# A change to a kernel

A Trainium2 kernel in raw Bass. Each change is traced through the code before it is run; then its result is given, and at the end why.

## The inputs

From the reference program:

~~~python
kernel_name = 'mk_gnn_preln_d4_gnn_r64_d5b215'
~~~

The reference program's inputs, by name, type and shape:

~~~text
x: float32 [100000, 64]
src: int32 [50000]
dst: int32 [50000]
edge_attr_32: float32 [50000, 32]
edge_weight: float32 [50000]
L0_gnn_ln_gamma: float32 [64]
L0_gnn_ln_beta: float32 [64]
L0_gnn_cheb_w: float32 [3, 64, 64]
L0_gnn_cheb_b: float32 [64]
L0_gnn_gat_w: float32 [64, 256]
L0_gnn_att_src: float32 [4, 64]
L0_gnn_att_dst: float32 [4, 64]
L0_gnn_gat_b: float32 [64]
L1_gnn_W1n: float32 [64, 128]
L1_gnn_b1n: float32 [128]
L1_gnn_W2n: float32 [128, 64]
L1_gnn_b2n: float32 [64]
L1_gnn_W1e: float32 [32, 64]
L1_gnn_b1e: float32 [64]
L1_gnn_W2e: float32 [64, 64]
L1_gnn_b2e: float32 [64]
L1_gnn_res_w: float32 [1]
L1_gnn_dp_scale: float32 [1]
L1_gnn_gamma: float32 [64]
L1_gnn_beta: float32 [64]
L2_gnn_W: float32 [64, 64]
L2_gnn_b: float32 [64]
L3_gnn_W: float32 [64, 128]
L3_gnn_b: float32 [64]
L3_gnn_gamma: float32 [64]
L3_gnn_beta: float32 [64]
~~~

## The kernel

This version passes the check below. Parts that the changes do not touch are left out, as marked.

~~~python
from contextlib import ExitStack
import concourse.bass as bass
from concourse import mybir
ALU = mybir.AluOpType
ACT = mybir.ActivationFunctionType
F32 = mybir.dt.float32
I32 = mybir.dt.int32
BF16 = mybir.dt.bfloat16
F16 = mybir.dt.float16
U8 = mybir.dt.uint8
AX_X = mybir.AxisListType.X
P = 128
C = 64
S = 8
G_ROWS = P * S
HALF = G_ROWS // 2
EDGES, NODES = 50000, 100000
GROUPS = -(-EDGES // G_ROWS)
EP = GROUPS * G_ROWS
NODE_GROUPS = -(-NODES // G_ROWS)
NP_ = NODE_GROUPS * G_ROWS
# ... lines 22 to 30 stand in the diff
PARTS = 3
CHUNK = EP // P
ALPHAS = 2 * HEADS + 1
EXCHANGES = (HEADS, HEADS, HEADS, HEADS + 1, HEADS)
BN_STEPS = 10
ODD_EVEN = (16 * ((GROUPS + 1) // 2), 16 * (GROUPS // 2))
RING = 4
HOT_RING = 16
FIRST_TILES = 96
def of_slot(r, n):
    return (n - r + RING - 1) // RING
def take_turns(stages):
    due = [(0, k, gen) for k, gen in enumerate(stages)]
    while due:
        due.sort(key=lambda x: x[:2])
        t, k, gen = due.pop(0)
        nxt = next(gen, None)
        if nxt is not None:
            assert nxt >= t, (nxt, t)
            due.append((nxt, k, gen))
def ring_loop(eng, n, *lags, lead=0, ring=RING):
    k_max = max(len(lags) + 1, lead)
    assert n > k_max + ring
    def step(group_of):
        started = []
        for k, stages in enumerate(lags):
            at = group_of(k)
            if at is not None:
                started += [s for s in (f(*at) for f in stages) if s is not None]
        take_turns(started)
    def fixed(s):
        def at(k):
            g = s - k
            return (g // ring, g % ring, g) if 0 <= g < n else None
        step(at)
    for s in range(k_max):
        fixed(s)
    turns = (n - k_max) // ring
    with eng.Fori(0, turns) as i:
        for q in range(ring):
            def at(k):
                off = k_max + q - k
                return i + off // ring, off % ring, i * ring + off
            step(at)
    for s in range(k_max + ring * turns, n + len(lags) - 1):
        fixed(s)
def hold(eng, sem, value):
    if not (isinstance(value, int) and value < 1):
        eng.wait_ge(sem, value)
        eng.sem_inc(HELD[0], 1)
def after(eng, sem, value):
    if not (isinstance(value, int) and value < 1):
        eng.wait_ge(sem, value)
def of_group(x, g):
    return x[:, bass.ds(g, 1)].rearrange("p a s -> p (a s)")
def half_turns(i, r):
    return i * 2 + r // 2
HELD = [None]
class Norm:
    def __init__(self, sem, t, name, per=1, small=None):
        self.per = per
        self.step, self.centred, self.squared, self.varied, self.rooted = (
            sem(f"{name}_{n}") for n in ("dve_step", "centred", "squared", "variance", "rooted"))
        self.xc, self.sq = t(name + "_xc", [P, S, C])[:], t(name + "_sq", [P, S, C])[:]
        self.sum, self.var, self.sd, self.rstd = (t(f"{name}_{n}", [P, S])[:] for n in ("sum", "var", "sd", "rstd"))
        if small is not None:
            self.sum, self.rstd = small[:, 0:S], small[:, S:2 * S]
    def dve(self, nc, dve, g, k, x, t=0):
        n = g * self.per + k
        yield t
        nc.vector.reduce_sum(self.sum, x, AX_X).then_inc(self.step, 1)
        yield t + 2
        dve.wait_ge(self.step, n * 3 + 1)
        nc.vector.scalar_tensor_tensor(out=self.xc, in0=spread(self.sum), scalar=-1.0 / C, in1=x, op0=ALU.mult,
                                       op1=ALU.add).then_inc(self.centred, 1)
        yield t + 4
        dve.wait_ge(self.squared, n + 1)
        nc.vector.reduce_sum(self.var, self.sq, AX_X).then_inc(self.step, 1)
        yield t + 5
        dve.wait_ge(self.step, n * 3 + 2)
        nc.vector.tensor_scalar(self.var, self.var, 1.0 / C, EPS, ALU.mult, ALU.add).then_inc(self.varied, 1)
        yield t + 7
        dve.wait_ge(self.rooted, n + 1)
# ... lines 114 to 116 left out
    def act(self, nc, act, g, k, t=0):
# ... lines 118 to 123 left out
        nc.scalar.activation(self.sd, self.var, ACT.Sqrt).then_inc(self.rooted, 1)
class NormScaled:
    def __init__(self, sem, t, name):
        self.step, self.centred, self.squared, self.varied, self.rooted, self.scaled = (
            sem(f"{name}_{n}") for n in ("dve_step", "centred", "squared", "variance", "rooted", "scaled"))
        self.xc, self.sq = t(name + "_xc", [P, 2, S, C])[:], t(name + "_sq", [P, S, C])[:]
        self.sum, self.var, self.sd, self.rstd = (t(f"{name}_{n}", [P, S])[:] for n in ("sum", "var", "sd", "rstd"))
    def dve(self, nc, dve, g, r, x, t=0):
# ... lines 132 to 145 left out
        dve.wait_ge(self.rooted, g + 1)
        nc.vector.reciprocal(self.rstd, self.sd).then_inc(self.step, 1)
    def act(self, nc, act, g, r, out, func, freed, t=0):
# ... lines 149 to 153 left out
        nc.scalar.activation(self.sd, self.var, ACT.Sqrt).then_inc(self.rooted, 1)
# ... lines 155 to 160 left out
class NormTwice:
    def __init__(self, sem, t, name, small=None):
        self.summed, self.step, self.centred, self.relu, self.squared, self.varied, self.rooted = (
            sem(f"{name}_{n}") for n in ("summed", "dve_step", "centred", "relu", "squared", "variance", "rooted"))
# ... lines 165 to 180 left out
    def scale(self, nc, dve, g, ticks=(5, 7, 8, 9, 11, 12)):
# ... lines 182 to 198 left out
        dve.wait_ge(self.rooted, g + 1)
# ... lines 200 to 210 left out
    def root(self, nc, act, g, tick=10):
        yield tick
        act.wait_ge(self.varied, g + 1)
        nc.scalar.activation(self.sd, self.var, ACT.Sqrt).then_inc(self.rooted, 1)
# ... lines 215 to 223 left out
def transpose_pairs(nc, out, rows, W):
    flat = rows.rearrange("p s c -> p (s c)")
    for n in range(S // 2):
        last = nc.tensor.transpose(out[:, P * n:P * n + P], flat[:, P * n:P * n + P], W.ident[:])
    return last
def transpose_back(nc, out, columns, W):
    for n in range(S):
        last = nc.tensor.transpose(out[:, C * n:C * n + C], columns[:, slot_cols(n)], W.ident[0:C, 0:C])
# ... lines 232 to 234 left out
        last = nc.tensor.matmul(out[:, HALF * h:HALF * h + HALF], weights[:, h], paired, start=True, stop=True)
# ... lines 236 to 241 left out
def sum_transposed(nc, out, parts, W, n):
    k = parts[0].shape[0]
    for q in range(n):
        at = slice(P * q, P * q + P) if n < S else slot_cols(q)
        for j in (0, 1):
            last = nc.tensor.matmul(out[:, k * q:k * q + k], parts[j][:, at], W.ident[0:k, 0:k],
# ... lines 248 to 251 left out
def spread(v, c=C):
    return v.unsqueeze(2).to_broadcast([P, S, c])
def along(v):
    return v.unsqueeze(1).to_broadcast([P, S, C])
class Bufs:
    pass
def build(nc, A, out):
    ctx = ExitStack()
    with ctx:
# ... lines 261 to 268 left out
        bank = lambda n, k=1: ps[:, 512 * n:512 * (n + k)]
        D = Bufs()
        D.xd, D.hs = (dram("d_" + name, (EP, C)) for name in ("xd", "hs"))
        D.sums1 = dram("d_sums1", (EP, C + 1))
        D.h, D.x1 = (dram("d_" + name, (EP + NP_, C)) for name in ("h", "x1"))
        D.x23 = dram("d_x23", (2 * EP + NP_, C))
        D.hd, D.x1d, D.x2d, D.x3d = D.h[0:EP], D.x1[0:EP], D.x23[0:EP], D.x23[EP + NP_:2 * EP + NP_]
        D.h_lone, D.x1_lone, D.x2_lone = (a[EP:EP + NP_] for a in (D.h, D.x1, D.x23))
        D.ext = dram("d_ext", (NP_, C + 2))
        D.dinv, D.pos = dram("d_dinv", (NP_, 1)), dram("d_pos", (NP_, 1), I32)
        D.ls, D.ls2 = (dram("d_" + name, (GROUPS, P, S), I32) for name in ("ls", "ls2"))
        D.same = dram("d_same", (1, EP), U8)
        D.final_idx = dram("d_final_idx", (GROUPS, P, S), I32)
        D.et = dram("d_et", (C, EP))
        D.pd = dram("d_pd", (C, EP))
        D.hh = dram("d_hh", (C, EP))
        D.att_s = dram("d_att_s", (HEADS, EP))
        D.att_d = dram("d_att_d", (2 * HEADS, EP))
        D.alpha = dram("d_alpha", (ALPHAS, EP))
        grp = lambda a: a.rearrange("(g p s) c -> g p s c", p=P, s=S)
        cols = lambda a: a.rearrange("f (g e) -> g f e", e=G_ROWS)
        W = Bufs()
        W.ident = sb("ident", [P, P])
        W.w02 = sb("w02", [P, P])
        W.w1 = sb("w1", [C, C])
        W.w2x2 = sb("w2x2", [C, C])
        W.gmean = sb("gmean", [P, P])
        W.gatw = sb("gatw", [P, 2, C])
        W.att = sb("att", [C, 2, HEADS])
        W.att_half = sb("att_half", [P, 2, HEADS])
        W.w1n = sb("w1n", [P, 2, P])
        W.w2n = sb("w2n", [P, C])
        W.w1e = sb("w1e", [2 * EDIM, P])
        W.w2e = sb("w2e", [P, P])
        W.l2w = sb("l2w", [P, 2, C])
        W.l3b = sb("l3b", [P, 2, C])
        W.l3ab = sb("l3ab", [P, 2, C])
        W.vecs = sb("vecs", [P, 16])
        VEC = ("cheb_b", "gat_b", "b1n", "b1e", "ln_gamma", "ln_beta", "b2n", "b2e", "dp", "res", "l2b",
               "l3b", "bn_gamma", "bn_beta")
        W.slanted = sb("slanted", [P, 2, 4])
# ... lines 310 to 312 left out
        W.rows = sb("rowvecs", [P, 4, C])
        W.idsE = sb("idsE", [P, 2 * GROUPS, S], I32)
        srcE, dstE = W.idsE[:, 0:GROUPS], W.idsE[:, GROUPS:2 * GROUPS]
        W.countE = sb("countE", [P, GROUPS, S])
        lastE = sb("lastE", [P, GROUPS, S])
        W.finE = sb("finE", [P, GROUPS, S], I32)
        W.posE = sb("posE", [P, GROUPS, S], I32)
        ewE = sb("ewE", [P, GROUPS, S])
        wE = sb("wE", [P, GROUPS, S])
        W.wdE = sb("wdE", [P, GROUPS, S])
        W.loneE = sb("loneE", [P, GROUPS, S], I32)
# ... lines 324 to 333 left out
        W.col, W.ewE, W.wE, W.same, W.lastE = col, ewE, wE, same, lastE
        W.cm, W.w02c, W.cm0, W.cm1, W.gamma1 = (sb(n, [P, P]) for n in ("cm", "w02c", "cm0", "cm1", "gamma1"))
        W.b2e_dp = sb("b2e_dp", [P, 1])
        W.base_b, W.base_slanted = sb("base_b", [P, 1]), sb("base_slanted", [P, 2])
        W.cm0b, W.w1cb, W.w2cb = (sb(n, [C + 1, C]) for n in ("cm0b", "w1cb", "w2cb"))
        W.ones_row, W.beta_rows = sb("ones_row", [1, P]), sb("beta_rows", [1, 2, P // C * 4, C])
        phase(degrees, W, D, bank, srcE, dstE, ewE)
        phase(fold_norms, W, D, bank)
        phase(lone_nodes, W, D, bank)
        phase(first_propagation, W, D, bank)
        phase(second_propagation, W, D, bank)
        with ExitStack() as kept:
            def sm(name, shape):
                return kept.enter_context(nc.sbuf_tensor("sm_" + name, shape, F32))
            M = Bufs()
            M.prev, M.nxt, M.last, M.fm, M.rm, M.gate, M.ones = (
                sm(n, [P, CHUNK]) for n in ("prev", "next", "last", "fm", "rm", "gate", "ones"))
            M.ad = sm("ad", [P, 2 * HEADS, CHUNK])
            M.back, M.own = (sm(n, [P, HEADS, CHUNK]) for n in ("back", "own"))
            phase(attention_sources, W, D, bank, M)
            phase(attention_weights, W, D, bank, M)
        phase(attention_sums, W, D, bank)
        phase(gated_messages, W, D, bank)
        phase(relu_messages, W, D, bank, out)
        stats = sb("bn_stats", [C, 2 * GROUPS * 6])
        phase(edge_convolution, W, D, bank, stats)
        phase(finish_rows, W, D, bank, out, stats)
def load_weights(sp, A, W, parts, loaded):
    col = W.col
    gw2, chw, attb, l3a = parts
    n = [0]
    def ld(o, i):
        n[0] += 16
        sp.dma_start(o, i).then_inc(loaded, 16)
    for h in (0, 1):
        lanes = slice(C * h, C * h + C)
        ld(gw2[lanes], A["L0_gnn_gat_w"].rearrange("k (h f) -> k h f", h=HEADS))
        ld(chw[lanes], A["L0_gnn_cheb_w"].rearrange("k i o -> i k o"))
        ld(W.w1n[lanes, h, :], A["L1_gnn_W1n"])
        ld(W.l2w[lanes, h, :], A["L2_gnn_W"])
        ld(W.l3b[lanes, h, :], A["l3_wt"][C:2 * C, :])
        ld(l3a[lanes], A["l3_wt"][0:C, :])
        for name, key in (("ln_gamma", "L0_gnn_ln_gamma"), ("ln_beta", "L0_gnn_ln_beta"),
                          ("cheb_b", "L0_gnn_cheb_b"), ("gat_b", "L0_gnn_gat_b"),
                          ("b2n", "L1_gnn_b2n"), ("b1e", "L1_gnn_b1e"), ("b2e", "L1_gnn_b2e"),
                          ("l2b", "L2_gnn_b"), ("l3b", "L3_gnn_b"),
                          ("bn_gamma", "L3_gnn_gamma"), ("bn_beta", "L3_gnn_beta")):
            ld(col[name][lanes], A[key].rearrange("(c a) -> c a", a=1))
    ld(col["b1n"], A["L1_gnn_b1n"].rearrange("(c a) -> c a", a=1))
    ld(col["dp"], A["L1_gnn_dp_scale"].rearrange("(c a) -> c a", a=1).to_broadcast([P, 1]))
    ld(col["res"], A["L1_gnn_res_w"].rearrange("(c a) -> c a", a=1).to_broadcast([P, 1]))
    ld(W.w1[:], A["L0_gnn_cheb_w"][1])
    ld(W.w2x2[:], A["L0_gnn_cheb_w"][2])
    for q in (0, 1):
        ld(W.gatw[C * q:C * q + C], A["L0_gnn_gat_w"].rearrange("k (a b f) -> b k a f", a=2, b=2)[q])
    for q, key in enumerate(("L0_gnn_att_src", "L0_gnn_att_dst")):
        ld(attb[:, q], A[key].unsqueeze(0).to_broadcast([C, HEADS, C]))
    ld(W.w2n[:], A["L1_gnn_W2n"])
    for h in (0, 1):
        ld(W.w1e[EDIM * h:EDIM * h + EDIM, C * h:C * h + C], A["L1_gnn_W1e"])
        ld(W.w2e[C * h:C * h + C, C * h:C * h + C], A["L1_gnn_W2e"])
    for q, key in enumerate(("L0_gnn_ln_gamma", "L0_gnn_ln_beta", "L1_gnn_gamma", "L1_gnn_beta")):
        ld(W.rows[:, q], A[key].unsqueeze(0).to_broadcast([P, C]))
    return n[0]
def degrees(nc, A, sem, W, D, bank, srcE, dstE, ewE):
    ctx = ExitStack()
    with ctx:
        t = lambda n, sh, dt=F32: ctx.enter_context(nc.sbuf_tensor(n, sh, dt))
        gw2 = t("gw2", [P, HEADS, C])
        chw = t("chw", [P, 3, C])
        attb = t("attb", [C, 2, HEADS, C])
        prod = t("attprod", [C, 2, HEADS, C])
        l3a = t("l3a", [P, C])
        dnE = t("dnE", [P, GROUPS, S], I32)
        idx0 = t("finidx", [P, GROUPS, S])
        line = t("dst_by_line", [P, 2, CHUNK], I32)
        alike = t("alike", [P, CHUNK], U8)
        hiS, loS, rem = (t(n, [P, GROUPS, S]) for n in ("hiS", "loS", "rem"))
        tmpI = t("tmpI", [P, GROUPS, S], I32)
        part = t("part", [P, GROUPS, S])
        vals = t("vals", [P, GROUPS, S, PARTS], BF16)
        iota_i = t("iota_i", [P, LO], I32)
        iota_hi = t("iota_hi", [P, P], BF16)
        iota_lo = t("iota_lo", [P, LO], F16)
# ... lines 418 to 434 stand in the diff
        with nc.Block() as block:
            @block.sync
            def _(sp):
                sp.dma_start(srcE, A["src_part"]).then_inc(src_in, 16)
                sp.dma_start(ewE[:], A["ew_part"]).then_inc(src_in, 16)
                sp.dma_start(dstE, A["dst_part"]).then_inc(dst_in, 16)
                sp.dma_start(dnE[:], A["next_part"]).then_inc(dst_in, 16)
                for q in (0, 1):
                    sp.dma_start(line[:, q], A["dst_line"][:, q:q + EP].rearrange("a (p n) -> p (a n)", p=P)
                                 ).then_inc(line_in, 16)
                sp.wait_ge(filled, 1)
                sp.dma_start(D.pos.rearrange("(p e) a -> p (e a)", p=P), nowhere[:]).then_inc(places_set, 16)
                sp.wait_ge(cleared, 1)
                loads.append(load_weights(sp, A, W, (gw2, chw, attb, l3a), weights_in))
                sp.wait_ge(alike_done, 1)
                sp.dma_start(D.same.rearrange("a (p n) -> p (a n)", p=P), alike[:]).then_inc(line_st, 16)
                sp.wait_ge(fin_done, 1)
# ... lines 452 to 459 stand in the diff
            @block.gpsimd
            def _(pool):
                nc.gpsimd.iota(iota_i[:], pattern=[[1, LO]], base=0, channel_multiplier=0)
                nc.gpsimd.memset(zero[:], 0.0).then_inc(iotas, 1)
                nc.gpsimd.memset(nowhere[:], int(NOWHERE)).then_inc(filled, 1)
                nc.gpsimd.iota(W.posE[:], pattern=[[G_ROWS, GROUPS], [1, S]], base=0, channel_multiplier=S
                               ).then_inc(pos_ready, 1)
                for x in (W.w02, W.w1e, W.w2e, W.gmean, W.w1n, W.l2w, W.l3b, W.l3ab, W.att_half, W.vecs):
                    last = nc.gpsimd.memset(x[:], 0.0)
                last.then_inc(cleared, 1)
                nc.gpsimd.memset(W.ident[:], 0.0).then_inc(cleared, 1)
                pool.wait_ge(cleared, 2)
                nc.gpsimd.affine_select(out=W.ident[:], in_=W.ident[:], compare_op=ALU.not_equal, fill=1.0,
                                        base=0, pattern=[[-1, P]], channel_multiplier=1).then_inc(cleared, 1)
                pool.wait_ge(places_set, 16)
                def scatter(i, r, g):
                    hold(pool, placed, g + 1)
                    hold(pool, products, (g - 3) * S + HOT_RING)
                    for q in range(S):
                        nc.gpsimd.indirect_dma_start(
                            out=D.pos, out_offset=bass.IndirectOffsetOnAxis(ap=near[:, r, q:q + 1], axis=0),
                            in_=at[:, r, q:q + 1], in_offset=None, bounds_check=NP_ - 1, oob_is_err=False
                        ).then_inc(landed[r], 16)
                ring_loop(pool, GROUPS, [scatter], lead=4)
                for r in range(RING):
                    pool.wait_ge(landed[r], 128 * of_slot(r, GROUPS))
            @block.vector
            def _(dve):
                n = [0]
                def done(ins):
                    n[0] += 1
                    ins.then_inc(dstep, 1)
                def wait():
                    dve.wait_ge(dstep, n[0])
                dve.wait_ge(dst_in, 32)
                done(nc.vector.tensor_tensor(W.lastE[:], dstE, dnE[:], ALU.not_equal))
                wait()
                done(nc.vector.tensor_scalar(idx0[:], W.lastE[:], -NOWHERE, NOWHERE, ALU.mult, ALU.add))
# ... lines 498 to 511 stand in the diff
                    wait()
                    if k < PARTS - 1:
                        done(nc.vector.tensor_copy(part[:], vals[:, :, :, k]))
                        wait()
                        done(nc.vector.tensor_tensor(rem[:], rem[:], part[:], ALU.subtract))
                dve.wait_ge(iotas, 1)
                done(nc.vector.tensor_copy(iota_hi[:], iota_i[:, 0:P]))
                done(nc.vector.tensor_copy(iota_lo[:], iota_i[:]))
                wait()
                hs, ls = (x[:].rearrange("p g s -> p (g s)") for x in (hiS, loS))
                v = vals[:].rearrange("p g s k -> p (g s) k")
                wide = lambda x, k: x.unsqueeze(1).to_broadcast([P, k, P])
                dve.sem_inc(products, HOT_RING)
                def hot(first):
                    def hot(i, r, tile):
                        tile = tile + first
                        dve.wait_ge(products, tile + 1)
                        one = bass.ds(tile, 1)
                        vt = v[:, one, :].rearrange("p a k -> p (a k)")
                        nc.vector.scalar_tensor_tensor(
                            out=hot_w[:, r], in0=wide(iota_hi[:], PARTS), scalar=hs[:, one],
                            in1=vt.unsqueeze(2).to_broadcast([P, PARTS, P]), op0=ALU.is_equal, op1=ALU.mult)
                        nc.vector.tensor_scalar(hot_lo[:, r], iota_lo[:], ls[:, one], None, ALU.is_equal
                                                ).then_inc(hots, 1)
                    return hot
                ring_loop(dve, FIRST_TILES, [hot(0)], ring=HOT_RING)
                dve.wait_ge(line_in, 32)
                nc.vector.tensor_tensor(alike[:], line[:, 0], line[:, 1], ALU.is_equal).then_inc(alike_done, 1)
                nc.vector.memset(W.same[:, EP:EP + 1], 0)
                done(nc.vector.tensor_scalar(W.loneE[:], srcE, EP, None, ALU.add))
                dve.wait_ge(weights_in, loads[0])
                for h in (0, 1):
                    lanes, out_cols = slice(C * h, C * h + C), slice(C * h, C * h + C)
                    done(nc.vector.tensor_tensor(W.w02[lanes, out_cols], chw[lanes, 0], chw[lanes, 2], ALU.subtract))
                    done(nc.vector.tensor_tensor(W.l3ab[lanes, h], l3a[lanes], W.l3b[lanes, h], ALU.subtract))
                    done(nc.vector.reduce_sum(W.gmean[lanes, out_cols], gw2[lanes].rearrange("k h f -> k f h"), AX_X))
                for at_col, slope in ((0, 0.01), (2, 0.1)):
                    for k, f in enumerate((slope, 1.0 - slope)):
                        done(nc.vector.tensor_scalar(W.slanted[:, k, at_col:at_col + 2], W.vecs[:, at_col:at_col + 2], f,
                                                     None, ALU.mult))
                for q in (0, 1):
                    done(nc.vector.tensor_tensor(prod[:, q], gw2[0:C], attb[:, q], ALU.mult))
                wait()
                done(nc.vector.tensor_scalar(W.gmean[:], W.gmean[:], 1.0 / HEADS, None, ALU.mult))
                done(nc.vector.tensor_scalar(W.gatw[:], W.gatw[:], 1.0 / HEADS, None, ALU.mult))
                done(nc.vector.tensor_scalar(W.w2x2[:], W.w2x2[:], 2.0, None, ALU.mult))
                for q in (0, 1):
                    done(nc.vector.reduce_sum(W.att[:, q], prod[:, q], AX_X))
                wait()
                done(nc.vector.tensor_copy(W.att_half[0:C, 0], W.att[:, 0]))
# ... lines 562 to 593 stand in the diff
                act.wait_ge(fin_done, 1)
                def places(i, r, g):
                    after(act, landed[r], i * 128)
                    nc.scalar.activation(near[:, r], of_group(W.finE, g), ACT.Copy)
                    nc.scalar.activation(at[:, r], of_group(W.posE, g), ACT.Copy).then_inc(placed, 1)
                ring_loop(act, GROUPS, [places])
                act.wait_ge(guarded, 1)
                nc.scalar.activation(root[:], deg[:], ACT.Sqrt).then_inc(rooted, 1)
def fold_norms(nc, A, sem, W, D, bank):
    ctx = ExitStack()
    with ctx:
        t = lambda n, sh, dt=F32: ctx.enter_context(nc.sbuf_tensor(n, sh, dt))
        scaled = t("fold_scaled", [P, P])
        turned = t("fold_turned", [C, C + 1])
        step, ready, product, loaded, beta_in, flat, copied, folded = (sem("fold_" + n) for n in (
            "step", "ready", "product", "loaded", "beta_in", "flat", "copied", "folded"))
        with nc.Block() as block:
            @block.sync
            def _(sp):
                for q, name in enumerate(("L0_gnn_ln_beta", "L1_gnn_beta")):
                    sp.dma_start(W.beta_rows[:, q], A[name].unsqueeze(0).unsqueeze(1).to_broadcast([1, S, C])
                                 ).then_inc(loaded, 16)
                sp.dma_start(W.cm0b[C:C + 1], A["L0_gnn_ln_beta"].unsqueeze(0)).then_inc(beta_in, 16)
                sp.wait_ge(loaded, 32)
            @block.vector
            def _(dve):
                nc.vector.memset(W.ones_row[:], 1.0)
                nc.vector.memset(W.cm[:], 0.0).then_inc(step, 1)
                dve.wait_ge(step, 1)
                nc.vector.memset(W.cm[0:C, 0:C], -1.0 / C)
                nc.vector.memset(W.cm[C:P, C:P], -1.0 / C).then_inc(step, 1)
                nc.vector.tensor_scalar(scaled[:], W.w02[:], W.col["ln_gamma"], None, ALU.mult).then_inc(step, 1)
                dve.wait_ge(step, 3)
                nc.vector.tensor_tensor(W.cm[:], W.cm[:], W.ident[:], ALU.add).then_inc(step, 1)
                dve.wait_ge(step, 4)
                for q, out, mat in ((0, W.cm0, W.cm), (2, W.cm1, W.cm), (2, W.gamma1, W.ident)):
                    nc.vector.tensor_tensor(out[:].rearrange("p (h c) -> p h c", h=2),
                                            mat[:].rearrange("p (h c) -> p h c", h=2),
                                            W.rows[:, q].unsqueeze(1).to_broadcast([P, 2, C]), ALU.mult)
                nc.vector.tensor_tensor(W.b2e_dp[:], W.col["b2e"], W.col["dp"], ALU.mult)
                dve.sem_inc(ready, 1)
                nc.vector.tensor_tensor(W.cm0b[0:C], W.cm[0:C, 0:C], W.rows[0:C, 0], ALU.mult).then_inc(flat, 1)
                dve.wait_ge(product, 1)
                nc.vector.tensor_copy(W.w02c[:], bank(0)[:, 0:P])
                nc.vector.tensor_tensor(W.base_b[:], bank(1)[:, 0:1], W.col["cheb_b"], ALU.add).then_inc(step, 1)
                dve.wait_ge(product, 2)
                nc.vector.tensor_copy(turned[:], bank(2)[0:C, 0:C + 1]).then_inc(copied, 1)
                dve.wait_ge(folded, 1)
                nc.vector.tensor_copy(W.w1cb[:], bank(3)[0:C + 1, 0:C])
                nc.vector.tensor_copy(W.w2cb[:], bank(3)[0:C + 1, C:2 * C]).then_inc(copied, 1)
                dve.wait_ge(step, 5)
                for k, f in enumerate((0.01, 0.99)):
                    nc.vector.tensor_scalar(W.base_slanted[:, k:k + 1], W.base_b[:], f, None, ALU.mult)
            @block.tensor
            def _(pe):
                pe.wait_ge(ready, 1)
                nc.tensor.matmul(bank(0)[:, 0:P], W.cm[:], scaled[:], start=True, stop=True)
                nc.tensor.matmul(bank(1)[:, 0:1], W.w02[:], W.col["ln_beta"], start=True, stop=True).then_inc(product, 1)
                pe.wait_ge(beta_in, 16)
                pe.wait_ge(flat, 1)
                nc.tensor.transpose(bank(2)[0:C, 0:C + 1], W.cm0b[:], W.ident[0:C + 1, 0:C + 1]).then_inc(product, 1)
                pe.wait_ge(copied, 1)
                nc.tensor.matmul(bank(3)[0:C + 1, 0:C], turned[:], W.w1[:], start=True, stop=True)
                nc.tensor.matmul(bank(3)[0:C + 1, C:2 * C], turned[:], W.w2x2[:], start=True, stop=True).then_inc(folded, 1)
def rows_by(nc, out, paired, weights, beta, W):
    nc.tensor.matmul(out, W.ones_row[:], beta.rearrange("a s c -> a (s c)"), start=True, stop=False)
    for q in range(S // 2):
        last = nc.tensor.matmul(out[:, P * q:P * q + P], paired[:, P * q:P * q + P], weights[:], start=False,
                                stop=q == S // 2 - 1)
    return last
def lone_nodes(nc, A, sem, W, D, bank):
    ctx = ExitStack()
    with ctx:
        t = lambda n, sh, dt=F32: ctx.enter_context(nc.sbuf_tensor("ln_" + n, sh, dt))
        col = W.col
        x, x1, x2, hb = (t(n, [P, RING, S, C]) for n in ("x", "x1", "x2", "hb"))
        ext = t("ext", [P, RING, S, C + 2])
        dinv, pos = t("dinv", [P, RING, S]), t("pos", [P, RING, S], I32)
        ya, yb = (t(n, [P, S, C]) for n in ("ya", "yb"))
        yaf, ybf = (t(n, [P, HALF]) for n in ("yaf", "ybf"))
# ... lines 674 to 685 left out
        with nc.Block() as block:
            @block.gpsimd
            def _(pool):
                def gather(i, r, g):
                    k, e = r // 2, half_turns(i, r)
                    if r % 2 == 0:
                        hold(pool, m["near_done"], e + 1)
                        hold(pool, xd_st[k], i * 16 + 16)
                        gather_rows(nc, pool, A["x"], near[:, k], xd[:, k], got_x[k], NP_ - 1)
                    else:
                        hold(pool, m["taken"], e - 1)
                        gather_rows(nc, pool, D.dinv, near[:, k], dd[:, k].unsqueeze(2), got_d[k], NP_ - 1)
                ring_loop(pool, NODE_GROUPS, [gather])
            @block.sync
            def _(sp):
# ... lines 701 to 706 left out
                def load(i, r, g):
# ... lines 708 to 710 left out
                    sp.dma_start(dinv[:, r], by_group(D.dinv)[g]).then_inc(tab_in[r], 16)
# ... lines 712 to 783 left out
            def _(pe):
# ... lines 785 to 793 left out
                def mean(i, r, g):
# ... lines 795 to 799 left out
                    for q in range(S // 2):
                        at = slice(P * q, P * q + P)
                        last = nc.tensor.transpose(bank(6)[:, at], hf[:, at], W.ident[:])
# ... lines 803 to 818 left out
            def _(act):
                act.sem_inc(m["tabbed"], RING)
                def a(i, r, g):
                    yield from norm_a.square(nc, act, g, (2, 2))
                    yield from norm_a.root(nc, act, g, 12)
                def tabs(i, r, g):
# ... lines 825 to 829 left out
                    nc.scalar.activation(ext[:, r, :, C], dinv[:, r], ACT.Copy)
# ... lines 831 to 850 left out
                def residual(i, r, g):
                    yield from norm_b.root(nc, act, g, 7)
# ... lines 853 to 862 left out
def first_propagation(nc, A, sem, W, D, bank):
    ctx = ExitStack()
    with ctx:
# ... lines 866 to 868 left out
        turned = bank(0, 2).rearrange("p (h n) -> p h n", h=2)[:, :, 0:S // 2 * (C + 1)]
# ... lines 870 to 876 left out
        names = ("msg_done", "yd_done", "msg_t", "yd_t", "yf_done", "pd_mm", "back", "evacuated", "carry", "weighed",
                 "placed", "beyond", "placed2")
# ... lines 879 to 881 left out
        with nc.Block() as block:
# ... lines 883 to 911 left out
            def _(dve):
# ... lines 913 to 922 left out
                def messages(i, r, g):
# ... lines 924 to 928 left out
                    nc.vector.tensor_tensor(ls[:, r], got[:, r, :, C + 1].bitcast(I32), of_group(W.loneE, g), ALU.min
                                            ).then_inc(m["placed"], 1)
                    yield 6
                    dve.wait_ge(m["placed"], g + 1)
                    nc.vector.tensor_scalar(beyond[:], ls[:, r], EP, EP + NP_, ALU.is_lt, ALU.mult).then_inc(m["beyond"], 1)
# ... lines 934 to 949 left out
            def _(pe):
                def b(i, r, g):
# ... lines 952 to 954 left out
                    for n in range(S):
                        last = nc.tensor.transpose(bank(4, 2)[0:C + 1, slot_cols(n)], msg[:, n], W.ident[:])
# ... lines 957 to 961 left out
                def c(i, r, g):
# ... lines 963 to 973 left out
                    for n in range(S):
                        at = (C + 1) * (n % (S // 2))
                        last = nc.tensor.transpose(turned[:, n // (S // 2), at:at + C + 1], sums[:, r % 2, slot_cols(n)],
                                                   W.ident[0:C + 1, 0:C + 1])
# ... lines 978 to 980 left out
            def _(act):
                def a(i, r, g):
                    yield from norm.square(nc, act, g)
                    yield from norm.root(nc, act, g)
# ... lines 985 to 988 left out
                def c(i, r, g):
# ... lines 990 to 996 left out
                    nc.scalar.activation(g1[:, r].rearrange("p (h s) c -> p h (s c)", h=2), turned, ACT.Copy
# ... lines 998 to 1003 left out
def second_propagation(nc, A, sem, W, D, bank):
    ctx = ExitStack()
    with ctx:
# ... lines 1007 to 1018 left out
        with nc.Block() as block:
# ... lines 1020 to 1082 left out
            def _(pe):
                def b(i, r, g):
# ... lines 1085 to 1087 left out
                    for n in range(S):
                        last = nc.tensor.transpose(bank(4, 2)[0:C + 1, slot_cols(n)], msg[:, r % 2, n], W.ident[:])
# ... lines 1090 to 1125 left out
def attention_sources(nc, A, sem, W, D, bank, M):
    ctx = ExitStack()
    with ctx:
# ... lines 1129 to 1136 left out
        ids, zero = t("sm_ids", [P, 3, CHUNK], I32), t("sm_zero", [P, CHUNK])
# ... lines 1138 to 1143 left out
        with nc.Block() as block:
# ... lines 1145 to 1196 left out
            def _(dve):
                n = [0]
                def done(ins):
                    n[0] += 1
                    ins.then_inc(mask_step, 1)
                def wait():
                    dve.wait_ge(mask_step, n[0])
# ... lines 1204 to 1208 left out
                done(nc.vector.memset(zero[:], 0.0))
                done(nc.vector.memset(M.ones[:], 1.0))
                wait()
                done(nc.vector.tensor_tensor_scan(M.fm[:], M.prev[:], zero[:], 1.0, ALU.mult, ALU.add))
                done(nc.vector.tensor_tensor_scan(rev(M.rm[:]), rev(M.nxt[:]), zero[:], 1.0, ALU.mult, ALU.add))
# ... lines 1214 to 1216 left out
                done(nc.vector.tensor_tensor(M.back[:], M.ad[:, HEADS:], M.last[:].unsqueeze(1).to_broadcast([P, HEADS, CHUNK]),
# ... lines 1218 to 1256 left out
def attention_weights(nc, A, sem, W, D, bank, M):
    ctx = ExitStack()
    with ctx:
# ... lines 1260 to 1263 left out
        prev, nxt, last, fm, rm, gate, ones, ad, back, own = (
            M.prev, M.nxt, M.last, M.fm, M.rm, M.gate, M.ones, M.ad, M.back, M.own)
# ... lines 1266 to 1272 left out
        with nc.Block() as block:
# ... lines 1274 to 1283 left out
            def _(pe):
                for n, k in enumerate(EXCHANGES):
                    pe.wait_ge(m["ex_ready"], 2 * n + 1)
                    for q in (0, 1):
                        last = nc.tensor.transpose(bank(q)[0:k, 0:P], ends[:, q, 0:k], W.ident[:])
                    last.then_inc(m["ends_t"], 1)
                    pe.wait_ge(m["ex_ready"], 2 * n + 2)
                    nc.tensor.transpose(bank(2)[:, 0:k], rows[0:k, 1, 1:P + 1], W.ident[0:k, 0:k]).then_inc(m["carry_t"], 1)
# ... lines 1292 to 1297 left out
            def _(dve):
                n, x = [0], [0]
                def done(ins):
                    n[0] += 1
                    ins.then_inc(m["step"], 1)
                def wait():
                    dve.wait_ge(m["step"], n[0])
# ... lines 1305 to 1328 left out
                def spread_back(k, values):
                    done(nc.vector.tensor_tensor(back[:, 0:k], values, last[:].unsqueeze(1).to_broadcast([P, k, CHUNK]), MUL))
# ... lines 1331 to 1386 left out
                done(nc.vector.tensor_tensor(as_[:], as_[:], last[:].unsqueeze(1).to_broadcast([P, HEADS, CHUNK]), MUL))
# ... lines 1388 to 1390 left out
def attention_sums(nc, A, sem, W, D, bank):
    ctx = ExitStack()
    with ctx:
# ... lines 1394 to 1408 left out
        with nc.Block() as block:
# ... lines 1410 to 1430 left out
            def _(pool):
                def own_rows(i, r, g):
# ... lines 1433 to 1435 left out
                    rows = hd[:, r % 2, 0:S // 2].unsqueeze(2).to_broadcast([P, S // 2, HEADS, C])
                    by = al[:, r % 2, 0:S // 2, HEADS:2 * HEADS].unsqueeze(3).to_broadcast([P, S // 2, HEADS, C])
# ... lines 1438 to 1440 left out
            def _(dve):
# ... lines 1442 to 1446 left out
                def a(i, r, g):
# ... lines 1448 to 1451 left out
                    by = hs[:, r % 2].unsqueeze(2).to_broadcast([P, S, HEADS, C])
                    wt = al[:, r % 2, :, 0:HEADS].unsqueeze(3).to_broadcast([P, S, HEADS, C])
# ... lines 1454 to 1481 left out
            def _(pe):
                def a(i, r, g):
# ... lines 1484 to 1486 left out
                    for n in range(S):
                        last = nc.tensor.transpose(bank(0)[:, ALPHAS * n:ALPHAS * (n + 1)],
                                                   alpha[:, r % 2, slot_cols(n)], W.ident[0:ALPHAS, 0:ALPHAS])
                    last.then_inc(m["al_t"], 1)
                def b(i, r, g):
# ... lines 1492 to 1494 left out
                    for h in (0, 1):
                        for j in range(S // 2):
                            for q in (0, 1):
                                last = nc.tensor.transpose(bank((2, 6)[h] + q)[:, P * j:P * j + P],
                                                           wide[:, r % 2, 2 * j + h, 2 * q:2 * q + 2].rearrange("p h c -> p (h c)"),
                                                           W.ident[:])
# ... lines 1501 to 1690 left out
def relu_messages(nc, A, sem, W, D, bank, out):
    ctx = ExitStack()
    with ctx:
# ... lines 1694 to 1708 left out
        with nc.Block() as block:
# ... lines 1710 to 1728 left out
            def _(pool):
                def gather(i, r, g):
                    hold(pool, inn[r], i * 16 + 16)
                    gather_rows(nc, pool, D.x23[0:EP + NP_], near[:, r], got[:, r], landed[r])
# ... lines 1733 to 1893 left out
def finish_rows(nc, A, sem, W, D, bank, out, stats):
    ctx = ExitStack()
    with ctx:
# ... lines 1897 to 1908 left out
        names = ("tail", "bn_step", "root", "z_done", "msg_done", "carry", "avg_done", "back", "res_done", "freed")
# ... lines 1910 to 1912 left out
        with nc.Block() as block:
# ... lines 1914 to 1926 left out
            def _(pool):
                pool.sem_inc(m["freed"], RING)
                def scatter(i, r, g):
                    hold(pool, ids_in[r], i * 16 + 16)
                    hold(pool, m["res_done"], g + 3)
                    for q in range(S):
                        nc.gpsimd.indirect_dma_start(
                            out=out, out_offset=bass.IndirectOffsetOnAxis(ap=near[:, r, q:q + 1], axis=0),
                            in_=res[:, r, q], in_offset=None, bounds_check=NP_ - 1, oob_is_err=False
# ... lines 1936 to 1941 left out
            def _(dve):
                n = [0]
                def done(ins):
                    n[0] += 1
                    ins.then_inc(m["bn_step"], 1)
                def wait():
                    dve.wait_ge(m["bn_step"], n[0])
# ... lines 1949 to 1958 left out
                dve.wait_ge(m["root"], 1)
# ... lines 1960 to 2002 left out
            def _(act):
                act.wait_ge(m["bn_step"], 5)
                nc.scalar.activation(sc[:, 1:2], sc[:, 0:1], ACT.Sqrt).then_inc(m["root"], 1)
# ... lines 2006 to 2014 left out
def lay_out(inputs):
# ... lines 2016 to 2031 left out
    a["x"] = np.concatenate([x, np.zeros((NP_ - NODES, C), x.dtype)])
    a["l3_wt"] = np.ascontiguousarray(a.pop("L3_gnn_W").T)
    return a
def kernel(**inputs):
# ... lines 2036 to 2041 left out
    out = nc.dram_tensor("out_0", (NP_, C), F32, kind="ExternalOutput").ap()
# ... lines 2043 to 2045 left out
~~~

## The check

Each version is built for the chip and then run in the instruction-level simulator with its race detector on. The run must end, and the outputs must be finite and agree with the reference within bounds. A version can fail by a data race, a semaphore race, a deadlock, NaN or inf, wrong values, a read of memory that it has not written, or a refusal by the build. The simulator fills memory that was never written with NaN and refuses most reads of bytes that still belong to an earlier tile.

## Change 1, to the kernel above

~~~diff
--- before.py
+++ after.py
@@ -22,9 +22,9 @@
 TILES = GROUPS * S
 HEADS = 4
 EDIM = 32
-LO_BITS = 10
-LO = 1 << LO_BITS
-HI = NP_ // LO
+HI_BITS = 7
+LO = NP_ >> HI_BITS
+TURNED = 7
 NOWHERE = 1.0e6
 FAR = 1.0e30
 EPS = 1e-5
@@ -418,17 +418,16 @@
         hot_w = t("hot_w", [P, HOT_RING, PARTS, P], BF16)
         hot_lo = t("hot_lo", [P, HOT_RING, LO], BF16)
         zero = t("zero_bf", [P, P], BF16)
-        deg = t("deg", [P, LO])
-        msk = t("degmask", [P, LO])
-        tab = t("tab", [P, LO])
-        root = t("root", [P, LO])
+        deg, msk, tab, root = (t(n, [P, 2, LO // 2]) for n in ("deg", "degmask", "tab", "root"))
+        histogram = bank(0, 2).rearrange("p (h n) -> p h n", h=2)[:, :, 0:LO // 2]
+        turned = t("tab_turned", [LO // TURNED, TURNED, P])
         nowhere = t("nowhere", [P, NP_ // P], I32)
         near, at = (t(n, [P, RING, S], I32) for n in ("near", "place"))
         (src_in, dst_in, line_in, weights_in, iotas, filled, pos_ready, cleared, dstep, fin_done, alike_done, guarded, hots,
-         products, rooted, tab_done, table_st, places_set, placed, line_st, same_in, fin_st) = map(sem, (
+         products, rooted, tab_done, tab_turned, tab_copied, table_st, places_set, placed, line_st, same_in, fin_st) = map(sem, (
             "src_loaded", "dst_loaded", "line_loaded", "weights_loaded", "iotas", "nowhere_filled", "positions",
             "weights_cleared", "degree_step", "final_ids", "alike_done", "degree_guarded", "onehots_built",
-            "products_done", "degree_rooted", "table_done", "table_stored", "places_set", "places_copied", "line_stored",
+            "products_done", "degree_rooted", "table_done", "table_turned", "table_copied", "table_stored", "places_set", "places_copied", "line_stored",
             "same_loaded", "final_ids_stored"))
         landed = [sem(f"places_written{r}") for r in range(RING)]
         loads = []
@@ -452,8 +451,8 @@
                 sp.dma_start(D.final_idx.rearrange("g p s -> p g s"), W.finE[:]).then_inc(fin_st, 16)
                 sp.wait_ge(line_st, 16)
                 sp.dma_start(W.same[:, 0:EP], D.same.to_broadcast([C + 1, EP])).then_inc(same_in, 16)
-                sp.wait_ge(tab_done, 1)
-                sp.dma_start(D.dinv.rearrange("(h l) c -> h (l c)", l=LO), tab[0:HI]).then_inc(table_st, 16)
+                sp.wait_ge(tab_copied, 1)
+                sp.dma_start(D.dinv.rearrange("(k l h) c -> l k (h c)", k=TURNED, h=P), turned[:]).then_inc(table_st, 16)
                 sp.wait_ge(fin_st, 16)
                 sp.wait_ge(same_in, 16)
                 sp.wait_ge(table_st, 16)
@@ -498,14 +497,14 @@
                 wait()
                 nc.vector.tensor_tensor(W.finE[:], idx0[:], dstE, ALU.add).then_inc(fin_done, 1)
                 dve.wait_ge(src_in, 32)
-                done(nc.vector.tensor_scalar(tmpI[:], srcE, LO_BITS, None, ALU.logical_shift_right))
+                done(nc.vector.tensor_scalar(tmpI[:], srcE, HI_BITS, None, ALU.logical_shift_right))
                 done(nc.vector.tensor_copy(rem[:], ewE[:]))
                 wait()
+                done(nc.vector.tensor_copy(loS[:], tmpI[:]))
+                wait()
+                done(nc.vector.tensor_scalar(tmpI[:], srcE, P - 1, None, ALU.bitwise_and))
+                wait()
                 done(nc.vector.tensor_copy(hiS[:], tmpI[:]))
-                wait()
-                done(nc.vector.tensor_scalar(tmpI[:], srcE, LO - 1, None, ALU.bitwise_and))
-                wait()
-                done(nc.vector.tensor_copy(loS[:], tmpI[:]))
                 for k in range(PARTS):
                     wait()
                     done(nc.vector.tensor_copy(vals[:, :, :, k], rem[:]))
@@ -562,32 +561,41 @@
                 done(nc.vector.tensor_copy(W.att_half[C:P, 1], W.att[:, 0]))
                 ring_loop(dve, TILES - FIRST_TILES, [hot(FIRST_TILES)], ring=HOT_RING)
                 dve.wait_ge(products, TILES + HOT_RING + 1)
-                done(nc.vector.tensor_scalar(msk[:], bank(0, 2), 0.0, None, ALU.is_gt))
-                done(nc.vector.tensor_scalar(deg[:], bank(0, 2), 0.0, None, ALU.is_le))
-                wait()
-                done(nc.vector.tensor_tensor(tab[:], msk[:], bank(0, 2), ALU.mult))
+                done(nc.vector.tensor_scalar(msk[:], histogram, 0.0, None, ALU.is_gt))
+                done(nc.vector.tensor_scalar(deg[:], histogram, 0.0, None, ALU.is_le))
+                wait()
+                done(nc.vector.tensor_tensor(tab[:], msk[:], histogram, ALU.mult))
                 wait()
                 nc.vector.tensor_tensor(deg[:], deg[:], tab[:], ALU.add).then_inc(guarded, 1)
                 dve.wait_ge(rooted, 1)
                 done(nc.vector.reciprocal(deg[:], root[:]))
                 wait()
                 nc.vector.tensor_tensor(tab[:], deg[:], msk[:], ALU.mult).then_inc(tab_done, 1)
+                dve.wait_ge(tab_turned, 1)
+                nc.vector.tensor_copy(turned[:].rearrange("l k h -> l (k h)"), bank(2, 2)[0:LO // TURNED, 0:TURNED * P]
+                                      ).then_inc(tab_copied, 1)
             @block.tensor
             def _(pe):
                 pe.wait_ge(iotas, 1)
                 for b in range(2):
-                    nc.tensor.matmul(bank(b), zero[0:1, :], zero[0:1, 0:1].to_broadcast([1, 512]), start=True, stop=False)
+                    nc.tensor.matmul(histogram[:, b], zero[0:1, :], zero[0:1, 0:1].to_broadcast([1, LO // 2]), start=True, stop=False)
                 def product(i, r, tile):
                     hold(pe, hots, tile + 1)
                     for k in range(PARTS):
                         for h in (0, 1):
-                            last = nc.tensor.matmul(bank(h), hot_w[:, r, k], hot_lo[:, r, 512 * h:512 * h + 512],
+                            last = nc.tensor.matmul(histogram[:, h], hot_w[:, r, k], hot_lo[:, r, LO // 2 * h:LO // 2 * (h + 1)],
                                                     start=False, stop=False)
                     last.then_inc(products, 1)
                 ring_loop(pe, TILES, [product], ring=HOT_RING)
                 for b in range(2):
-                    last = nc.tensor.matmul(bank(b), zero[0:1, :], zero[0:1, 0:1].to_broadcast([1, 512]), start=False, stop=True)
+                    last = nc.tensor.matmul(histogram[:, b], zero[0:1, :], zero[0:1, 0:1].to_broadcast([1, LO // 2]), start=False, stop=True)
                 last.then_inc(products, 1)
+                hold(pe, tab_done, 1)
+                for k in range(TURNED):
+                    last = nc.tensor.transpose(bank(2, 2)[0:LO // TURNED, P * k:P * k + P],
+                                               tab[:].rearrange("p h n -> p (h n)")[:, LO // TURNED * k:LO // TURNED * (k + 1)],
+                                               W.ident[:])
+                last.then_inc(tab_turned, 1)
             @block.scalar
             def _(act):
                 act.wait_ge(pos_ready, 1)
~~~

### Trace

1. Hunks in order.
 - Constants: `LO_BITS`, `HI` removed; `HI_BITS = 7`, `LO = NP_ >> 7`, `TURNED = 7`.
 - Buffers: `deg`, `msk`, `tab`, `root` become `[P, 2, LO // 2]`; `histogram` is a view of banks 0 and 1; `turned` is new; semaphores `tab_turned` and `tab_copied` are new.
 - sync: the store to `D.dinv` waits for `tab_copied` and reads `turned`.
 - vector, first: `loS` takes the shifted id, `hiS` the masked id.
 - vector tail and tensor: histogram views, seven transposes into banks 2 and 3, a copy to `turned`.

2. Constants. GROUPS = 49, EP = 50176, NODE_GROUPS = 98, NP_ = 100352. LO = 100352 / 128 = 784 exactly, LO // 2 = 392, LO // TURNED = 112. Every id below NP_ has a low part 0..127 and a high part 0..783. No printed line still uses `HI` or `LO_BITS`; the unprinted lines cannot be checked.

3. Buffers and names. The tuple holds 13 + 11 = 24 names against 24 strings, with `tab_turned` and `tab_copied` at the places of "table_turned" and "table_copied". Per partition `hot_lo` falls from 32768 to 25088 bytes, the four tables fall from 16384 to 12544, and `turned` adds 3584. SBUF use drops.

4. One-hots. `loS` is copied from `tmpI`, a `wait()` follows, and only then does the mask overwrite `tmpI`. The `hiS` copy is followed by the loop's leading `wait()`. `iota_hi` holds 0..127, exact in BF16, and `iota_lo` holds 0..783, exact in F16. `iota_i` has 784 columns, so its slice `0:P` exists. The compares remain exact.

5. Histogram matmuls. `histogram[:, h]` is 392 fp32 at the start of bank h, 1568 of 2048 bytes. Tile 0, a middle tile and tile 391 all use `hot_lo[:, r, 392h:392(h+1)]`; the second slice ends at 784. The zero matmul with `start=True` clears the bits of the whole bank and writes the 392 columns that the rest accumulate into. Columns 392..511 of each bank are neither written nor read: would a reader touch them? `histogram` cuts them off, so no.

6. Tables. DVE waits for `products >= TILES + HOT_RING + 1` = 392 + 16 + 1 = 409: 16 come from `dve.sem_inc`, 392 from the products and 1 from the closing zero matmul. Each vector instruction has one PSUM input and SBUF outputs of shape `[P, 2, 392]`. ACT's Sqrt uses `deg` and `root` of equal shape after `guarded`. The product into `tab` signals `tab_done` on completion.

7. Transposes. `hold(pe, tab_done, 1)` covers `tab`. For k = 0 the input is tab columns 0..111 and the output bank 2 columns 0..127 on 112 partitions; k = 3 ends at column 511; k = 4 starts at 512, in bank 3; k = 6 reads 672..783 and writes 768..895. No output crosses a bank. Operands are fp32 and the identity is 128 by 128, as 128 input partitions require. Nothing else in this phase uses banks 2 and 3.

8. Values and store. Partition l, block k, column h of `turned` holds tab[h, 112k + l], which is node (112k + l) * 128 + h. The rearrange `"(k l h) c -> l k (h c)"` with k = 7, h = 128 gives exactly that address, and both sides are `[112, 7, 128]`. DVE waits for `tab_turned`, SP for `tab_copied`. The indexing is right.

9. Cycles. PE waits for DVE's `tab_done`; DVE waits for `rooted`; ACT gets there after `places`, which needs `landed`; Pool needs `products` and `placed`. PE has finished its products by then and DVE needs nothing more from SP except loads issued earlier. SP waits for `tab_copied` last. No loop of waits appears.

10. The other new operand of PE is `W.ident`. In this phase PE did not read it before. Who orders its writer? Pool writes it with `memset(W.ident[:], 0.0).then_inc(cleared, 1)`, then `pool.wait_ge(cleared, 2)`, then `affine_select(out=W.ident[:], ...).then_inc(cleared, 1)`, which takes `cleared` to 3. The waits on `cleared` in this phase are SP's `>= 1` and Pool's `>= 2`. Nobody waits for 3. Later phases read the identity after this phase's block has ended.

11. Could another chain close it? PE waits for `iotas`, `hots` and `tab_done`. `iotas` is incremented by a memset before the affine_select. `hots` and `tab_done` come from DVE, whose waits are `dst_in`, `iotas`, `src_in`, `products`, `line_in`, `weights_in` and `rooted`. `weights_in` goes back to SP's `cleared >= 1`, which precedes the affine_select.

12. `rooted` leads to ACT, whose `after(act, landed[r], i * 128)` waits from i = 1 on for scatters that Pool issued after the affine_select; for example, i = 1, r = 0 waits for 128 from group 0. So a path exists through Pool's program order: affine_select, then an indirect DMA, then `landed`. Does that DMA's completion show that the affine_select has completed? `landed` counts the DMA's own data, and Pool issued that DMA without waiting for the affine_select. The Trainium skill, on the GPSIMD engine, states that consecutive Pool instructions are no barrier between the eight cores, and that completion gates only what waits on that instruction's own semaphore.

13. After the affine_select, Pool's block has only waits, `hold`'s `sem_inc` on `HELD[0]`, and indirect DMAs; no later Pool compute instruction carries an increment that could stand for it. `sem_inc` is sequencer work, and by the PSUM page of the Trainium skill the sequencer waits only for earlier instructions to be dispatched, so its increment is no completion signal for the affine_select here. `pool.wait_ge(places_set, 16)` goes back to `filled`, which also precedes the affine_select. The read of `W.ident` by the first transpose is therefore unordered with the write.

14. In simulated time the affine_select ends long before the transposes, so values should come out right; only the race detector would object. The remaining doubt is whether the detector counts Pool's program order through a DMA's increment as ordering, which no printed line decides.

15. Forecast: indexing, banks, shapes, space and the new semaphore pairs hold. The single fault is the missing wait for the third `cleared`, a race between the affine_select's write and PE's read of `W.ident`. It is expected to be reported as a data race, with a sizeable chance that the DMA path is accepted and the version passes.

Verdict before the run: it fails with a data race (chance of passing: 45 in 100).

### Result

The version failed with a data race.

~~~text
RaceCondition: Single-core race (core 0)
READ(ident) without proper synchronization with prior op WRITE(ident) which is Pool instruction #21, but this READ is only synchronized with Pool instructions through #20.
Prior Instruction I-142 :  PL TensorScalarAffineSelect out=[dt.float32@ident_set:[[128, 128], [1, 128]]] in=[R[Pool_val_1065353216_143], dt.float32@ident_set:[[128, 128], [1, 128]]] base=0 pattern=[[-1, 128]] channel_multiplier=1 compare_op=AluOpType.not_equal fill_value=nan  update:S[weights_cleared]++1
Current Instruction I-1395 :  PE Matmult out=[dt.float32@ps_set+1024:[[4096, 112], [1, 128]]] in=[dt.float32@ident_set:[[128, 128], [1, 128]], dt.float32@tab_set:[[784, 128], [1, 112]]] start_tensor_calc=True stop_tensor_calc=True is_transpose=True tile_size=(128, 128) tile_position=(0, 0) 
~~~

## Trying a fix

Step 10 found this: I-142, Pool instruction #21, is the `affine_select` that brings `cleared` ("weights_cleared") to 3; I-1395 is PE's first transpose, ordered only through #20. PE needs `cleared` at 3 before that read; nothing earlier on PE reads `W.ident`.

~~~diff
--- before.py
+++ after.py
@@ -592,4 +592,5 @@
                 last.then_inc(products, 1)
                 hold(pe, tab_done, 1)
+                pe.wait_ge(cleared, 3)
                 for k in range(TURNED):
                     last = nc.tensor.transpose(bank(2, 2)[0:LO // TURNED, P * k:P * k + P],
~~~

The third increment of `cleared` comes from the `affine_select` itself, so its completion now orders the write before all seven transposes. Pool makes exactly three increments and waits on nothing that PE does after this point, so the count is reachable and no cycle arises. No space is added. What remains is a fault hidden behind the first, perhaps in the copy or store of `turned`, which the trace found sound. Chance of passing: 90 in 100.

The patched version passed the check.

The run confirms that waiting on `cleared` at 3, the `affine_select`'s own increment, closes the race and that the rest of the change passes; the patched version was not run on a chip. The patch cures the fault and orders nothing beyond that write before the transposes. No part of the change is given up. No other printed place needs the wait, and the fault that the forecast feared behind the first did not show.

## Why change 1 failed

The deciding rule goes with the message and the Trainium skill's GPSIMD page: consecutive Pool instructions are no barrier, so another engine's read needs an order that covers the write, such as a wait on its increment or on that of a later Pool compute instruction, and here a later indirect DMA's increment was none. The longer path through scatters, `landed`, `rooted` and `tab_done` therefore does not carry the write.

The same unwaited `affine_select` stands in the passing kernel, protected because no other printed line of that block reads `W.ident`; its other readers are in later phases, after the block.

Whether on a chip a lagging core would really leave stale rows until the transposes was not run.

The trace in hindsight. Steps 10 to 13 decided it: the write, the two existing waits, and the failure of the detour through `landed`. Three statements are false, none of them deciding. Step 6 says "Each vector instruction has one PSUM input", but the add into `deg`, the reciprocal and the last product into `tab` have none. Step 11's list of DVE's waits leaves out DVE's own `dstep`, which adds no path from Pool. The third is step 9, "SP waits for `tab_copied` last". SP later waits for `fin_st`, `same_in` and `table_st`, each 16; these are its own DMAs, so the finding of no cycle stands. Recounted and right: 784 and 112, 24 names, 409, 392 tiles, the byte figures, and 896 transposed columns within two banks.

The result settles step 14's doubt: the DMA's increment did not count as ordering for the `affine_select`. Step 14's "ends long before" was a guess about timing that the message does not test. Step 2 could not check the unprinted lines for `HI` and `LO_BITS`; the patched version passed with those lines unchanged.

To carry over. When a change adds a phase's first read, on another engine, of a constant that a compute instruction writes, check that an order covers the constant's last write, such as a wait for that write's own increment, or for that of a later compute instruction or an explicit drain on the writer's engine, or for a chain of increments in which some engine has waited for one of these, or the end of the writer's block; a path through a later indirect DMA of the same Pool queue did not order it here.
